# A change to a kernel

A Trainium2 kernel in raw Bass. Each change is traced through the code before it is run; then its result is given, and at the end why.

## The inputs

The reference program's inputs, by name, type and shape:

~~~text
L0_attn_x: float32 [1, 1024, 256]
L0_attn_Wqkv: float32 [256, 768]
L0_attn_bqkv: float32 [768]
L0_attn_Wo: float32 [256, 256]
L0_attn_bo: float32 [256]
L0_ffn_ln1_w: float32 [256]
L0_ffn_ln2_w: float32 [256]
L0_ffn_wq: float32 [256, 2048]
L0_ffn_wk: float32 [256, 512]
L0_ffn_wv: float32 [256, 512]
L0_ffn_wo: float32 [2048, 256]
L0_ffn_qnorm_w: float32 [2048]
L0_ffn_knorm_w: float32 [512]
L0_ffn_router_w: float32 [256, 8]
L0_ffn_router_bias: float32 [8]
L0_ffn_wg: float32 [8, 256, 128]
L0_ffn_wu: float32 [8, 256, 128]
L0_ffn_wd: float32 [8, 128, 256]
L1_attn_Wdt: float32 [256, 256]
L1_attn_bdt: float32 [256]
L1_attn_Wb: float32 [256, 256]
L1_attn_bb: float32 [256]
L1_attn_Wc: float32 [256, 256]
L1_attn_bc: float32 [256]
L1_attn_a_raw: float32 [256, 16]
L1_attn_B_base: float32 [256, 16]
L1_attn_C_base: float32 [256, 16]
L1_attn_D: float32 [256]
L1_ffn_gate_weight: float32 [32, 256]
L1_ffn_gate_up_proj: float32 [32, 192, 256]
L1_ffn_down_proj: float32 [32, 256, 96]
~~~

## The kernel

This version passes the check below. Parts that the changes do not touch are left out, as marked.

~~~python
from contextlib import ExitStack
import concourse.bass as bass
from concourse import mybir
F32 = mybir.dt.float32
F32R = mybir.dt.float32r
BF16 = mybir.dt.bfloat16
U32 = mybir.dt.uint32
ALU = mybir.AluOpType
ACT = mybir.ActivationFunctionType
X_AXIS = mybir.AxisListType.X
P = 128
S = 1024
D = 256
KD = D // P
NT = S // P
CH = 512
NC = S // CH
TC = CH // P
H1, HD1 = 16, 16
PR1 = H1 // 2
H2, KV2, DH2, RD = 16, 4, 128, 64
E1, I1, TOP1 = 8, 128, 2
E2, I2, TOP2 = 32, 96, 8
WIDTH = (I1, I2)
BLOCKS = (E1 * I1 // P, E2 * I2 // P)
THRESHOLD = 0.8
NST = 16
DT_MIN = 0.0001
MASKED = -1.0e30
PIECE = 1024
GROUPS = (0, 2, 3, 4, 5, 1)
SCAN_INPUTS = ((0, 0), (0, 2), (1, 0), (0, 1), (1, 2), (1, 1))
def weight_stream():
    out = []
    for c in range(NC):
        out += [(("wqkv", c, k), k, 3 * D) for k in range(KD)]
        out.append((("wo1", c), 2, KD * D))
    for c in range(NC):
        out += [(("w2", c, g), 3 + g, KD * CH) for g in GROUPS]
        out += [(("wo2", c, j), 9 + j, 4 * D) for j in range(KV2)]
    out += [(("moe", 0, b), 13 + b, 2 * KD * P + D) for b in range(BLOCKS[0])]
    out += [(("ssm", c, w), 21 + w, KD * D) for c, w in SCAN_INPUTS]
    out += [(("moe", 1, b), 24 + b, 2 * KD * P + D) for b in range(BLOCKS[1])]
    return out
N_PIECES = 24 + BLOCKS[1]
def spread(main, side, margin=0, phase=0.999):
    out, at = [], 0
    for n, run in enumerate(main):
        out += run
        upto = min(len(side), int((n + 1) * len(side) / (len(main) - margin) + phase))
        out += side[at:upto]
        at = upto
    return out + side[at:]
def norm_steps(stage, c):
    return [("norm", stage, c)] + [("normT", stage, c, k) for k in range(KD)]
SIDES = {(1, 0): (1, 0.0), (1, 1): (1, 0.999), (2, 0): (1, 0.999), (2, 1): (1, 0.999)}
def softmax_steps(units, blocks, side, shape):
    out, behind = [], []
    for n, u in enumerate(units):
        runs = []
        for b in blocks(u):
            runs += [[("score",) + b], behind] if runs else [[("score",) + b] + behind]
            behind = [("pv",) + b]
        out += spread(runs, side(n), *shape)
    return out + behind + side(len(units))
ALL = "all"
def tile_range(c):
    return (0, NT) if c == ALL else (TC * c, TC * c + TC)
def norm_ring(stage):
    return "T" if stage == 3 else "M"
def attention1(c):
    def maxima(g):
        out = []
        for p in (2 * g, 2 * g + 1):
            for t in range(TC * c, TC * c + TC):
                out += [("max1", c, t, p, None)] if c == 0 else [("max1", c, t, p, i) for i in (0, 1)]
            out.append(("qT1", c, p, 1))
        return out
    def side(g):
        out = [("out1", c, g - 1)] if g else []
        if g < 3:
            out += maxima(g + 1)
        if g == 2:
            out += norm_steps(0, 1) if c == 0 else norm_steps(1, 0)
        return out
    tiles = range(TC * c, TC * c + TC)
    out = [("qkv1", tiles[0])]
    for t in tiles[1:]:
        out += [("qkv1", t)] + [("kT1", t - 1, half) for half in (0, 1)]
    out += [("kT1", tiles[-1], half) for half in (0, 1)]
    out += [("qT1", c, p, 0) for p in range(PR1)]
    out += maxima(0)
    blocks = lambda g: [(c, g, sb, i) for sb in range(TC * c + TC) for i in (0, 1)]
    out += [(s[0] + "1",) + s[1:] if s[0] in ("score", "pv") else s for s in softmax_steps(range(4), blocks, side, SIDES[1, c])]
    out += [("aT1", c, k) for k in range(KD)]
    out += [("wo1", c, tp) for tp in range(TC // 2)]
    return out
def attention2(c):
    units = [(c, j, hp) for j in range(KV2) for hp in range(2)]
    def maxima(u):
        out = [("qT2", u, i) for i in (0, 1)]
        for t in range(TC * c, TC * c + TC):
            out += [("max2", u, t, None)] if c == 0 else [("max2", u, t, i) for i in (0, 1)]
        return out + [("mT2", u)]
    def side(n):
        first = [("out2", units[n - 1])] if n else []
        last = [("wo2", units[n - 1], i, tp) for tp in range(TC // 2) for i in (0, 1)] if n else []
        more = maxima(units[n + 1]) if n + 1 < len(units) else []
        if n % 2 == 0 and n + 2 < len(units):
            more = more + [("rope", c, t, units[n + 2][1]) for t in range(TC)]
        if c == NC - 1 and n == 0:
            more = more + norm_steps(2, 0) + [("router", 0, 0), ("pick", 0, 0), ("combine", 0, 0), ("combT", 0, 0)]
        half = min(len(more), 5)
        return first + more[:half] + last + more[half:]
    out = [("qkv2", c, 0, tp) for tp in range(TC // 2)]
    out.append(("rms2", c, "k"))
    keys = [("rope", c, t, "k") for t in range(TC)] + [("kT2", c, j) for j in range(KV2)]
    if c == 0:
        keys += norm_steps(1, 1)
    out += spread([[("qkv2", c, g, tp)] for g in range(2, 6) for tp in range(TC // 2)], keys)
    out.append(("rms2", c, "q"))
    out += spread([[("qkv2", c, 1, tp)] for tp in range(TC // 2)], [("rope", c, t, 0) for t in range(TC)])
    out += maxima(units[0])
    blocks = lambda u: [(u, sb) for sb in range(TC * c + TC)]
    return out + [(s[0] + "2",) + s[1:] if s[0] in ("score", "pv") else s for s in softmax_steps(units, blocks, side, SIDES[2, c])]
ACT_SLOTS, PART_SLOTS, SHARE_SLOTS = 6, 3, 4
def expert_jobs(stage):
    n, jobs = BLOCKS[stage], []
    for first, last in [(0, 3)] + [(b, b + 1) for b in range(3, n - 3)] + [(n - 3, n)]:
        jobs += [(b, c) for c in range(NC) for b in range(first, last)]
    return jobs
def experts(stage, ready, opening, closing):
    jobs, out, ready = expert_jobs(stage), [], set(ready)
    weighed = downs = 0
    def weigh(upto):
        nonlocal weighed
        while weighed < upto and jobs[weighed][1] in ready and weighed - downs < PART_SLOTS:
            out.append(("weigh", stage) + jobs[weighed])
            weighed += 1
    for i, job in enumerate(jobs):
        while any(b <= job[0] - 3 for b, _ in jobs[downs:i]):
            weigh(i)
            out.append(("down", stage) + jobs[downs])
            downs += 1
            weigh(i)
        before = weighed
        assert i - weighed < ACT_SLOTS
        out.append(("gateup", stage) + job)
        for step in opening.get(i, []):
            out.append(step)
            if step[0] == "combT":
                ready.add(step[2])
        weigh(i + 1)
        if i == len(jobs) - 1:
            out.append(("add", stage, 0))
        while downs < before and downs <= i - 2:
            out.append(("down", stage) + jobs[downs])
            downs += 1
            weigh(i + 1)
    out += [("sumT", stage, 0)] + closing
    while downs < len(jobs):
        weigh(len(jobs))
        out.append(("down", stage) + jobs[downs])
        downs += 1
    return out
def all_steps():
    out = norm_steps(0, 0) + attention1(0) + attention1(1)
    for c in range(NC):
        out += attention2(c)
    out += experts(0, [0], {0: [("norm", 2, 1)],
                            1: [("normT", 2, 1, k) for k in range(KD)] + [("router", 0, 1)],
                            2: [("pick", 0, 1), ("combine", 0, 1)], 3: [("combT", 0, 1)]},
                   [("norm", 3, 0)])
    out += [("normT", 3, 0, k) for k in range(KD)] + [("add", 0, 1), ("sumT", 0, 1), ("norm", 3, 1), ("rates",)]
    for n, (c, w) in enumerate(SCAN_INPUTS):
        out += [("proj", c, w, ob) for ob in range(KD)]
        if (c, w) == (0, 0):
            out.append(("soft", 0))
        elif (c, w) == (0, 2):
            out += [("normT", 3, 1, k) for k in range(KD)]
        elif (c, w) == (0, 1):
            out.append(("soft", 1))
    for ob in range(KD):
        out += [("scan", ob, n) for n in range(NST)] + [("y", ob)]
    out += [("yT", tp) for tp in range(NT // 2)]
    out += norm_steps(4, 0) + [("norm", 4, 1)]
    return out + experts(1, [], {1: [("normT", 4, 1, k) for k in range(KD)] + [("router", 1, ALL)],
                                 2: [("pick", 1, ALL)], 3: [("combine", 1, ALL)],
                                 4: [("share", 1, ALL)] + [("combT", 1, c) for c in range(NC)]},
                         []) + [("add", 1, 1), ("sumT", 1, 1)]
STEPS = all_steps()
RINGS = {
    "T": {"qkv1": (1, 1), "max1": (1, 1), "score1": (1, 1), "qkv2": (1, 1), "max2": (1, 1), "score2": (1, 1),
          "gateup": (1, 1), "sumT": (1, 1), "proj": (1, 1), "normT": (1, 1)},
    "M": {"normT": (1, 1), "kT1": (1, 1), "qT1": (1, 2), "out1": (1, 1), "aT1": (1, 1), "wo1": (1, 1),
          "kT2": (1, 1), "qT2": (1, 1), "mT2": (1, 1), "out2": (1, 1), "wo2": (1, 1), "router": (1, 1),
          "combT": (1, 1), "acc": (2, 1), "yT": (1, 1)},
    "O": {"o1": (1, 0), "o2": (2, 0), "y": (2, 0), "acc": (2, 1)},
}
def ring_table(ring):
    kinds = RINGS[ring]
    released, filled, n, table = [0, 0], [0, 0], 0, {}
    for step in STEPS:
# ... lines 204 to 210 left out
        elif ring == "O":
# ... lines 212 to 217 left out
            else:
                continue
        if key[0] not in kinds:
            continue
        slots, ends = kinds[key[0]]
        table[key] = []
        for _ in range(slots):
            s = n % 2
            filled[s] += ends > 0 and key[0] != "acc"
            table[key].append((s, released[s], filled[s], released[s] + ends))
            released[s] += ends
            n += 1
    return table
def ordinals():
    count, out = {}, {}
    for step in STEPS:
        count[step[0]] = count.get(step[0], 0) + 1
        out[step] = count[step[0]]
    return out
def build(nc, a, out_dram):
    tab = {r: ring_table(r) for r in RINGS}
    nth = ordinals()
    stream = weight_stream()
    mts = [st for st in STEPS if st[0] == "mT2"]
    outs = [st for st in STEPS if st[0] == "out2"]
    sums = [st for st in STEPS if st[0] == "sumT"]
    gus = [st for st in STEPS if st[0] == "gateup"]
    order = {name: n for n, (name, _, _) in enumerate(stream)}
    with ExitStack() as ctx:
        def psum(name, shape):
            return ctx.enter_context(nc.psum_tensor(name, shape, F32))
        def sb(name, shape, dt=F32):
            return ctx.enter_context(nc.sbuf_tensor(name, shape, dt))
        sems = {}
        def sem(name):
            if name not in sems:
                sems[name] = ctx.enter_context(nc.semaphore(name))
            return sems[name]
# ... lines 256 to 281 left out
        FN, RN = 17440, 16 * 1024
        fr = sb("fr", [P, FN])
        rr = sb("rr", [P, RN], F32R)
        class Carve:
            def __init__(self, base, limit):
                self.base, self.limit, self.at = base, limit, 0
            def take(self, *dims):
                n = int(np_prod(dims))
                v = self.base[:, self.at:self.at + n]
                self.at += n
                assert self.at <= self.limit, (self.at, self.limit)
                if len(dims) == 2:
                    return v.rearrange("p (a b) -> p a b", b=dims[1])
                if len(dims) == 3:
                    return v.rearrange("p (a b c) -> p a b c", b=dims[1], c=dims[2])
                return v
        def np_prod(dims):
            n = 1
            for d in dims:
                n *= d
            return n
# ... lines 303 to 312 left out
        kT1 = r.take(PR1, S)
        qT1 = r.take(H1, CH)
        f, r = Carve(fr, FN), Carve(rr, RN)
        q_tok = f.take(TC, H2, DH2)
# ... lines 317 to 330 left out
        pick = r.take(2, P)
        oTh = r.take(2, CH)
        oTl = r.take(2, CH)
        combT = qkw[:, 0]
# ... lines 335 to 369 left out
        scratch = nc.dram_tensor("share_scratch", (2, E2, S), F32).ap()
        n0 = order[("moe", 0, 0)]
        def w_slot(n):
            return n % 2 if n < n0 else (n0 % 2, (n0 + 1) % 2, 2)[(n - n0) % 3]
        def w_before(n):
            return n - 2 if n < n0 + 2 else None if n == n0 + 2 else n - 3
        def split_views(n):
            i = w_slot(n)
            return (w_hi3, w_lo3) if i == 2 else (w_hi[:, i], w_lo[:, i])
# ... lines 379 to 385 left out
        def last_down(st, c):
            return nth[[("down",) + j for j in jobs if (j[0], j[2]) == (st, c)][-1]]
        def acc_bank(c, ring_slot):
            return psM[ring_slot][:] if c else psO[:, ring_slot]
        block = ctx.enter_context(nc.Block())
        def wait_full(eng, ring, use, i=0):
            slot, _, fills, _ = tab[ring][use][i]
            eng.wait_ge(sem(f"{ring}_full{slot}"), fills)
            return slot
        def rope_part(which, t):
            if which == "k":
                return k_tok[:, t], r_k[:, t:t + 1]
            return q_tok[:, t, 4 * which:4 * which + 4], r_q[:, t:t + 1]
        def wait_read(eng, ring, use, i=0):
            slot, _, _, ends = tab[ring][use][i]
            eng.wait_ge(sem(f"{ring}_read{slot}"), ends)
        @block.sync
        def _(sp):
            def load_x(c):
                sp.dma_start(x[:, TC * c:TC * c + TC], a["x"][:, c * CH:(c + 1) * CH].rearrange("a (t p) d -> p (a t) d", p=P))\
                    .then_inc(sem(f"x_loaded{c}"), 16)
            load_x(0)
            rows, to_share = [], list(jobs)
            def spread_shares(stage, upto):
                while to_share and to_share[0][0] == stage and to_share[0][1] <= upto:
                    job = to_share.pop(0)
                    st, b, c = job
                    n, segments, _ = share_dmas[job]
                    if b == 0:
                        k = nth[("combT", st, c)]
                        wait_read(sp, "M", ("combT", st, c))
                        e_n = (E1, E2)[st]
                        sp.dma_start(scratch[st, 0:e_n, c * CH:(c + 1) * CH], combT[0:e_n]).then_inc(sem("combT_stored"), 16)
                        sp.wait_ge(sem("combT_stored"), 16 * k)
                    if n == 0:
                        wait_full(sp, "M", [k for k in STEPS if k[0] == "wo2"][-1])
                    if n >= SHARE_SLOTS:
                        sp.wait_ge(sem("weighed"), n - SHARE_SLOTS + 1)
# ... lines 424 to 426 left out
            for n, (name, at, width) in enumerate(stream):
                if n >= 2:
                    sp.wait_ge(sem("w_split"), n - 1)
                sp.dma_start(w_raw[:, n % 2, 0:width], a["weights"][at, :, 0:width]).then_inc(sem(f"w_loaded{n % 2}"), 16)
                if name[0] == "w2" and name[2] != 1:
                    g = name[2]
                    if len(rows) >= 2:
                        wait_read(sp, "T", rows[-2])
                    sp.dma_start(qkw[:, len(rows) % 2], a["qkw"][g].partition_broadcast(P)).then_inc(
                        sem(f"row_loaded{len(rows) % 2}"), 16)
                    rows.append(("qkv2", name[1], g, TC // 2 - 1))
# ... lines 438 to 455 left out
        def _(pool):
            g = nc.gpsimd
            chained = [0]
            def link(ins):
                chained[0] += 1
                ins.then_inc(sem("pool_chain"), 1)
                pool.wait_ge(sem("pool_chain"), chained[0])
# ... lines 463 to 520 left out
            for step in STEPS:
# ... lines 522 to 530 left out
                if kind == "score2":
# ... lines 532 to 537 left out
                    if sbk == 0:
                        if u == (c, 0, 0):
                            wait_full(pool, "M", ("kT2", c, KV2 - 1))
                        else:
                            wait_full(pool, "M", outs[nth[("out2", u)] - 2])
                        g.tensor_scalar(p_sum, pr, 1.0, 0.0, ALU.mult, ALU.add).then_inc(sem("p_sum"), 1)
                    else:
# ... lines 545 to 547 left out
                if kind == "weigh":
# ... lines 549 to 551 left out
                    if n > PART_SLOTS:
                        pool.wait_ge(sem("down_done"), n - PART_SLOTS)
                    g.tensor_tensor(aTl[:, s], act[:, at], aTh[:, s].bitcast(F32), ALU.subtract).then_inc(sem("act_lo"), 1)
                if kind == "scan":
                    n = nth[step]
# ... lines 557 to 567 left out
        def _(sc):
            s_ = nc.scalar
            chained = [0]
            def link(ins):
                chained[0] += 1
                ins.then_inc(sem("act_chain"), 1)
                sc.wait_ge(sem("act_chain"), chained[0])
            def full(ring, use, i=0):
                return wait_full(sc, ring, use, i)
            def read(ring, slot, ins):
                ins.then_inc(sem(f"{ring}_read{slot}"), 1)
            sc.wait_ge(sem("consts_loaded"), 16 * 7)
            roots, squares = 0, 0
            for step in STEPS:
# ... lines 582 to 628 left out
                elif kind == "out1":
# ... lines 630 to 632 left out
                    if nth[step] > 1:
                        wait_full(sc, "M", ("out1", c, g - 1) if g else ("out1", c - 1, 3))
                    s_.activation(o1_T, psO[:, o], ACT.Copy).then_inc(sem("o1_out"), 1)
                elif kind == "aT1":
# ... lines 637 to 656 left out
                    sc.wait_ge(sem("r_ready"), nth[("rms2", c, "k" if which == "k" else "q")])
                    tok, r_ = rope_part(which, t)
                    s_.activation(tok[:, :, RD:DH2], tok[:, :, RD:DH2], ACT.Copy, scale=r_).then_inc(sem("pass_scaled"), 1)
# ... lines 660 to 663 left out
                elif kind == "qT2":
                    u, i = step[1], step[2]
                    m = full("M", step)
                    n = nth[("mT2", u)]
                    s_.activation(qTh[:, n % 2, i], psM[m][:], ACT.Copy).then_inc(sem("qT2_hi"), 1)
                elif kind == "mT2":
                    m = full("M", step)
# ... lines 671 to 680 left out
                elif kind == "out2":
# ... lines 682 to 685 left out
                    if n > 1:
                        wait_full(sc, "M", ("wo2", outs[n - 2][1], 1, 1))
                    s_.activation(oTh, psO[:], ACT.Copy).then_inc(sem("oTh_ready"), 1)
                elif kind == "router":
# ... lines 690 to 711 left out
                elif kind == "weigh":
# ... lines 713 to 715 left out
                    if n > PART_SLOTS:
                        sc.wait_ge(sem("down_done"), n - PART_SLOTS)
                    s_.activation(aTh[:, s], act[:, at], ACT.Copy).then_inc(sem("act_hi"), 1)
                elif kind == "add":
                    _, st, c = step
# ... lines 721 to 751 left out
        def _(ve):
            v = nc.vector
            chained = [0]
            def link(ins):
                chained[0] += 1
                ins.then_inc(sem("dve_chain"), 1)
                ve.wait_ge(sem("dve_chain"), chained[0])
            def full(ring, use, i=0):
                return wait_full(ve, ring, use, i)
            def read(ring, slot, ins):
                ins.then_inc(sem(f"{ring}_read{slot}"), 1)
            def stats(src, c):
                for i in range(TC):
                    v_ins = v.bn_stats(bn6[:, i], src(i))
                link(v_ins)
                for i in range(TC):
                    v_ins = v.bn_aggr(mv[:, i], bn6[:, i])
                link(v_ins)
            roots = 0
            def root():
                nonlocal roots
                roots += 1
                ve.wait_ge(sem("root_ready"), roots)
                link(v.reciprocal(rs[:, 2, :], rs[:, 1, :]))
            def layernorm(c, dst):
                stats(lambda i: x[:, TC * c + i], c)
                v.tensor_scalar(rs[:, 0, :], mv[:, :, 1], 1e-5, None, ALU.add).then_inc(sem("var_ready"), 1)
                root()
                for i in range(TC):
                    ins = v.tensor_scalar(dst(i), x[:, TC * c + i], mv[:, i, 0:1], rs[:, 2, i:i + 1],
                                          ALU.subtract, ALU.mult)
                return ins
            def rmsnorm(c):
                stats(lambda i: xn[:, TC * c + i], c)
                link(v.tensor_tensor(rs[:, 1, :], mv[:, :, 0], mv[:, :, 0], ALU.mult))
                v.scalar_tensor_tensor(rs[:, 0, :], rs[:, 1, :], 1e-6, mv[:, :, 1], ALU.add, ALU.add)\
                    .then_inc(sem("var_ready"), 1)
                root()
                for i in range(TC):
                    ins = v.tensor_scalar(normed[:, i], xn[:, TC * c + i], rs[:, 2, i:i + 1], None, ALU.mult)
                return ins
            v.memset(psO[:], 0.0).then_inc(sem("psO_clear"), 1)
            early = 6
            v.memset(qT1[:, 0:early].bitcast(F32), 0.0).then_inc(sem("qT1_clear"), 1)
            ve.wait_ge(sem("x_loaded0"), 16)
            for step in STEPS:
                kind = step[0]
                if kind == "norm":
# ... lines 800 to 804 left out
                    elif st == 2:
                        for i in (0, 1):
                            wait_read(ve, "M", ("wo2", (c, KV2 - 1, 1), i, TC // 2 - 1))
                    elif st == 3:
                        wait_read(ve, "T", ("sumT", 0, c))
                    elif st == 4:
                        wait_read(ve, "M", ("yT", NT // 2 - 1))
                    if st in (0, 3, 4):
                        layernorm(c, lambda i: normed[:, i]).then_inc(sem("normed_ready"), 1)
                    elif st == 1:
                        link(layernorm(c, lambda i: xn[:, TC * c + i]))
# ... lines 816 to 822 left out
                elif kind == "normT":
# ... lines 824 to 834 left out
                    if step == ("normT", 0, 0, KD - 1):
                        v.memset(qT1[:, early:].bitcast(F32), 0.0).then_inc(sem("qT1_clear"), 1)
                elif kind == "qkv1":
                    t = step[1]
# ... lines 839 to 857 left out
                    read("M", m, v.tensor_copy(qT1[64:P, 2 * p + 1, :], psM[m][64:P, :]))
# ... lines 859 to 869 left out
                elif kind == "out1":
# ... lines 871 to 873 left out
                    if nth[step] > 1:
                        wait_read(ve, "M", ("out1", c, g - 1) if g else ("out1", c - 1, 3))
                    link(v.reciprocal(den1, o4[:, :, :, HD1]))
                    read("M", m, v.tensor_tensor(a_tok.rearrange("p t (h d) -> p t h d", d=HD1)[:, :, 4 * g:4 * g + 4],
# ... lines 878 to 883 left out
                    read("M", m, v.tensor_tensor(xTl[:, k, c * CH:(c + 1) * CH], psM[m][:],
                                         xTh[:, k, c * CH:(c + 1) * CH].bitcast(F32), ALU.subtract))
# ... lines 886 to 893 left out
                    read("M", m, v.tensor_tensor(x[:, t:t + 2], x[:, t:t + 2], psM[m][:].rearrange("p (a b) -> p a b", b=D), ALU.add))
# ... lines 895 to 909 left out
                elif kind == "rms2":
# ... lines 911 to 920 left out
                        v.reciprocal(r_k[:], ms[:, 1, :]).then_inc(sem("r_ready"), 1)
                    else:
                        link(v.reciprocal(r_q[:], ms[:, 1, :]))
                        v.tensor_scalar(r_q[:], r_q[:], DH2 ** -0.5, None, ALU.mult).then_inc(sem("r_ready"), 1)
                    ve.wait_ge(sem("r_ready"), nth[step])
                elif kind == "rope":
# ... lines 927 to 931 left out
                    HR = RD // 2
# ... lines 933 to 948 left out
                    read("M", m, v.tensor_tensor(kTl[:, j, cols], psM[m][:], kTh[:, j, cols].bitcast(F32), ALU.subtract))
                elif kind == "qT2":
                    u, i = step[1], step[2]
                    m = full("M", step)
                    n = nth[("mT2", u)]
                    ve.wait_ge(sem("qT2_hi"), nth[step])
                    read("M", m, v.tensor_tensor(qTl[:, n % 2, i], psM[m][:], qTh[:, n % 2, i].bitcast(F32), ALU.subtract))
                elif kind == "max2":
                    _, u, t, i = step
                    s = full("T", step)
                    if t == TC * u[0] and i in (None, 0):
                        if nth[("mT2", u)] == 1:
                            ve.wait_ge(sem("pick_ready"), 1)
                        else:
                            wait_full(ve, "M", mts[nth[("mT2", u)] - 2])
                    w = (t + 1) * P
                    if i is None:
# ... lines 966 to 969 left out
                elif kind == "out2":
# ... lines 971 to 975 left out
                    if n > 1:
                        for tp in range(TC // 2):
                            wait_read(ve, "M", ("wo2", outs[n - 2][1], 1, tp))
                    read("M", m, v.reciprocal(rden[:], psM[m][:, 0:2 * TC].rearrange("p (a b) -> p a b", b=TC)))
                elif kind == "wo2":
                    _, u, i, tp = step
                    m = full("M", step)
                    wait_read(ve, "M", ("out2", u))
                    if i or u[1] or u[2]:
                        wait_read(ve, "M", ("wo2", u, 0, tp) if i else ("wo2", outs[nth[("out2", u)] - 2][1], 1, tp))
                    for b in (0, 1):
                        t = 2 * tp + b
# ... lines 988 to 1000 left out
                        read("M", m, v.tensor_tensor(logits[:], lg, tok1[:].unsqueeze(2).to_broadcast([P, NT, E2]), ALU.subtract))
# ... lines 1002 to 1066 left out
                elif kind == "weigh":
# ... lines 1068 to 1071 left out
                    wait_read(ve, "T", ("gateup",) + step[1:])
                    v.tensor_tensor(act[:, at], act[:, at], share[:, job % SHARE_SLOTS], ALU.mult).then_inc(sem("weighed"), 1)
                elif kind == "add":
                    _, st, c = step
# ... lines 1076 to 1086 left out
                elif kind == "rates":
                    ve.wait_ge(sem("rate_exp"), 1)
                    v.tensor_tensor(bc_s[:], mats[:, 1], mats[:, 2], ALU.mult).then_inc(sem("bc_ready"), 1)
                    v.tensor_scalar(sp_s[:, 2], sp_s[:, 1], 1.0, None, ALU.add).then_inc(sem("rate_one"), 1)
                    ve.wait_ge(sem("rate_one"), 1)
                    link(v.scalar_tensor_tensor(sp_s[:, 1], sp_s[:, 2], -1.0, sp_s[:, 1], ALU.add, ALU.subtract))
# ... lines 1093 to 1111 left out
                elif kind == "soft":
                    c = step[1]
                    cols = slice(c * CH, (c + 1) * CH)
                    ve.wait_ge(sem("sp_exp"), c + 1)
                    v.tensor_scalar(sp_c, sp_b, 1.0, None, ALU.add).then_inc(sem("sp_one"), 1)
                    ve.wait_ge(sem("sp_one"), c + 1)
                    link(v.scalar_tensor_tensor(sp_b, sp_c, -1.0, sp_b, ALU.add, ALU.subtract))
# ... lines 1119 to 1141 left out
                    read("M", m, v.tensor_tensor(x[:, 2 * tp:2 * tp + 2], x[:, 2 * tp:2 * tp + 2],
                                         psM[m][:].rearrange("p (a b) -> p a b", b=D), ALU.add))
        @block.tensor
        def _(pe):
            mm = nc.tensor.matmul
            tr = nc.tensor.transpose
            def take(ring, key, i=0):
                slot, releases, _, _ = tab[ring][key][i]
                if releases:
                    pe.wait_ge(sem(f"{ring}_read{slot}"), releases)
                return slot
            def filled(ring, slot, ins):
                ins.then_inc(sem(f"{ring}_full{slot}"), 1)
            def weights(name):
                n = order[name]
                pe.wait_ge(sem("w_split"), n + 1)
                return split_views(n)
            def three(out, hi, lo, rhi, rlo, start=True, stop=True):
                mm(out, hi, rlo, start=start, stop=False)
                mm(out, lo, rhi, start=False, stop=False)
                return mm(out, hi, rhi, start=False, stop=stop)
            pe.wait_ge(sem("ident_ready"), 1)
            pe.wait_ge(sem("psO_clear"), 1)
            for step in STEPS:
# ... lines 1166 to 1175 left out
                elif kind == "qkv1":
# ... lines 1177 to 1182 left out
                    for k in range(KD):
                        hi, lo = wk[k]
                        for b, (a0, a1) in enumerate(((0, CH), (CH, 3 * D))):
                            ins = three(psT[s][:, b, 0:a1 - a0], xTh[:, k, tc], xTl[:, k, tc], hi[:, a0:a1], lo[:, a0:a1],
                                        start=k == 0, stop=k == KD - 1)
                        if k == KD - 1:
                            filled("T", s, ins)
                elif kind == "kT1":
                    t, half = step[1], step[2]
                    pe.wait_ge(sem("stack_lo"), t + 1)
                    m = take("M", step)
                    ks = k_stack.rearrange("p h e -> p (h e)")
                    for j in range(4):
                        a0 = (4 * half + j) * P
                        ins = tr(psM[m][:, j * P:(j + 1) * P], ks[:, a0:a0 + P], ident[:])
                    filled("M", m, ins)
                elif kind == "qT1":
                    _, c, p, again = step
                    pe.wait_ge(sem("stack_lo"), TC * (c + 1))
                    if again:
                        for use in [k for k in tab["T"] if k[0] == "max1" and k[1] == c and k[3] == p][-2:]:
                            wait_read(pe, "T", use)
                    m = take("M", step)
# ... lines 1206 to 1208 left out
                    filled("M", m, ins)
                elif kind == "max1":
                    _, c, t, p, i = step
                    for half in (0, 1):
                        wait_read(pe, "M", ("kT1", TC * c + TC - 1, half))
                    wait_read(pe, "M", ("qT1", c, p, 0))
                    if nth[step] == 1:
                        pe.wait_ge(sem("consts_ready"), 1)
# ... lines 1217 to 1219 left out
                    for b in (0, 1):
                        if i is None:
                            h, a0, a1 = 2 * p + b, 0, w
                        else:
                            h, a0, a1 = 2 * p + i, b * CH, min(w, b * CH + CH)
                        last = a1 == w
                        ins = mm(psT[s][:, b, 0:a1 - a0], qT1[:, h, tc], kT1[:, p, a0:a1], start=True, stop=not last)
                        if last:
                            ins = mm(psT[s][:, b, a1 - a0 - P:a1 - a0], ident_b[:], mask_q[:], start=False, stop=True)
                    filled("T", s, ins)
                elif kind == "score1":
                    _, c, g, sbk, i = step
                    p = 2 * g + i
                    wait_read(pe, "M", ("qT1", c, p, 1))
                    s = take("T", step)
                    diag_block = sbk >= TC * c
                    off = max(0, sbk - TC * c) * P
                    for b in (0, 1):
                        ins = mm(psT[s][:, b, off:CH], kT1[:, p, sbk * P:(sbk + 1) * P], qT1[:, 2 * p + b, off:CH],
                                 start=True, stop=not diag_block)
                        if diag_block:
                            ins = mm(psT[s][:, b, off:off + P], ident_b[:], mask_k[:], start=False, stop=True)
                    filled("T", s, ins)
                elif kind == "pv1":
# ... lines 1244 to 1246 left out
                    o = tab["O"][("o1", c, g)][0][0]
                    if sbk == 0 and i == 0 and nth[("out1", c, g)] > 2:
                        pe.wait_ge(sem("o1_out"), nth[("out1", c, g)] - 2)
                    off = max(0, sbk - TC * c) * P
                    for b in (0, 1):
# ... lines 1252 to 1255 left out
                    ins.then_inc(sem("pv1_done"), 1)
                elif kind == "out1":
                    _, c, g = step
                    pe.wait_ge(sem("o1_out"), nth[step])
# ... lines 1260 to 1263 left out
                elif kind == "aT1":
                    _, c, k = step
                    for g in range(4):
                        wait_read(pe, "M", ("out1", c, g))
                    m = take("M", step)
                    for i in range(TC):
                        ins = tr(psM[m][:, i * P:(i + 1) * P], a_tok[:, i, k * P:(k + 1) * P], ident[:])
                    filled("M", m, ins)
                elif kind == "wo1":
                    _, c, tp = step
                    for k in range(KD):
                        wait_read(pe, "M", ("aT1", c, k))
                    hi, lo = weights(("wo1", c))
                    m = take("M", step)
                    for i in (0, 1):
                        for k in range(KD):
                            tc = slice((TC * c + 2 * tp + i) * P, (TC * c + 2 * tp + i + 1) * P)
                            ins = three(psM[m][:, i * D:(i + 1) * D], xTh[:, k, tc], xTl[:, k, tc],
                                        hi[:, k * D:(k + 1) * D], lo[:, k * D:(k + 1) * D], start=k == 0, stop=k == KD - 1)
                    filled("M", m, ins)
                elif kind == "qkv2":
                    _, c, g, tp = step
                    wait_read(pe, "M", ("normT", 1, c, KD - 1))
                    hi, lo = weights(("w2", c, g))
                    s = take("T", step)
                    for i in (0, 1):
                        t = TC * c + 2 * tp + i
                        tc = slice(t * P, (t + 1) * P)
                        for k in range(KD):
                            ins = three(psT[s][:, i], xTh[:, k, tc], xTl[:, k, tc], hi[:, k * CH:(k + 1) * CH],
                                        lo[:, k * CH:(k + 1) * CH], start=k == 0, stop=k == KD - 1)
                    filled("T", s, ins)
                elif kind == "kT2":
                    _, c, j = step
                    pe.wait_ge(sem("roped"), nth[("rope", c, TC - 1, "k")])
                    pe.wait_ge(sem("pass_scaled"), nth[("rope", c, TC - 1, "k")])
                    m = take("M", step)
                    for i in range(TC):
                        ins = tr(psM[m][:, i * P:(i + 1) * P], k_tok[:, i, j], ident[:])
                    filled("M", m, ins)
                elif kind == "qT2":
                    u, i = step[1], step[2]
                    c, j, hp = u
                    pe.wait_ge(sem("roped"), nth[("rope", c, TC - 1, j)])
                    pe.wait_ge(sem("pass_scaled"), nth[("rope", c, TC - 1, j)])
                    m = take("M", step)
                    for t in range(TC):
                        ins = tr(psM[m][:, t * P:(t + 1) * P], q_tok[:, t, 4 * j + 2 * hp + i], ident[:])
                    filled("M", m, ins)
                elif kind == "max2":
                    _, u, t, i = step
                    c, j, hp = u
                    for h in (0, 1):
                        wait_read(pe, "M", ("qT2", u, h))
                    wait_read(pe, "M", ("kT2", c, KV2 - 2))
                    wait_read(pe, "M", ("kT2", c, KV2 - 1))
                    s = take("T", step)
                    n = nth[("mT2", u)]
                    tc = slice((t % TC) * P, (t % TC + 1) * P)
                    w = (t + 1) * P
                    for b in (0, 1):
                        if i is None:
                            h, a0, a1 = b, 0, w
                        else:
                            h, a0, a1 = i, b * CH, min(w, b * CH + CH)
                        last = a1 == w
                        ins = mm(psT[s][:, b, 0:a1 - a0], qTh[:, n % 2, h, tc], kTh[:, j, a0:a1], start=True, stop=not last)
                        if last:
                            ins = mm(psT[s][:, b, a1 - a0 - P:a1 - a0], ident_b[:], mask_q[:], start=False, stop=True)
                    filled("T", s, ins)
                elif kind == "mT2":
                    u = step[1]
                    keys = [k for k in tab["T"] if k[0] == "max2" and k[1] == u][-2:]
                    for key in keys:
                        wait_read(pe, "T", key)
                    m = take("M", step)
                    for i in range(TC):
                        ins = tr(psM[m][:, i * P:(i + 1) * P], neg_max[:, i], ident[:])
                    filled("M", m, ins)
                elif kind == "score2":
                    _, u, sbk = step
                    c, j, hp = u
                    n = nth[("mT2", u)]
                    wait_read(pe, "M", ("mT2", u))
                    s = take("T", step)
                    diag_block = sbk >= TC * c
                    off = max(0, sbk - TC * c) * P
                    kb = slice(sbk * P, (sbk + 1) * P)
                    for b in (0, 1):
                        out = psT[s][:, b, off:CH]
                        three(out, kTh[:, j, kb], kTl[:, j, kb], qTh[:, n % 2, b, off:CH], qTl[:, n % 2, b, off:CH], stop=False)
                        ins = mm(out, pick[:, b], negmT[:, n % 2, off:CH], start=False, stop=not diag_block)
                        if diag_block:
                            ins = mm(psT[s][:, b, off:off + P], ident_b[:], mask_k[:], start=False, stop=True)
                    filled("T", s, ins)
                elif kind == "pv2":
                    _, u, sbk = step
                    c, j, hp = u
                    n = nth[step]
                    wait_read(pe, "T", ("score2",) + step[1:])
                    for tp in (0, 1):
                        wait_read(pe, "T", ("qkv2", c, 1, tp))
                    if sbk == 0:
                        if nth[("out2", u)] > 1:
                            pe.wait_ge(sem("oT_ready"), nth[("out2", u)] - 1)
                        else:
                            pe.wait_ge(sem("o1_out"), 4 * NC)
                    off = max(0, sbk - TC * c) * P
                    for b in (0, 1):
                        ins = mm(psO[:, b, off:CH], v_tok[:, sbk, j * DH2:(j + 1) * DH2], probs[:, n % 2, b, off:CH],
                                 start=sbk == 0, stop=sbk == TC * c + TC - 1)
                    ins.then_inc(sem("pv2_done"), 1)
                elif kind == "out2":
                    u = step[1]
                    c = u[0]
                    pe.wait_ge(sem("p_sum"), nth[("score2", u, TC * c + TC - 1)])
                    m = take("M", step)
                    for i in (0, 1):
                        for t in range(TC):
                            at = i * TC + t
                            ins = mm(psM[m][:, at:at + 1], p_sum[:, i, t * P:(t + 1) * P], ones[:, 0:1], start=True, stop=True)
                    filled("M", m, ins)
                elif kind == "wo2":
                    _, u, i, tp = step
                    c, j, hp = u
                    pe.wait_ge(sem("oT_ready"), nth[("out2", u)])
                    hi, lo = weights(("wo2", c, j))
                    m = take("M", step)
                    w = slice((2 * hp + i) * D, (2 * hp + i + 1) * D)
                    for b in (0, 1):
                        tc = slice((2 * tp + b) * P, (2 * tp + b + 1) * P)
                        ins = three(psM[m][:, b * D:(b + 1) * D], oTh[:, i, tc], oTl[:, i, tc], hi[:, w], lo[:, w])
                    filled("M", m, ins)
                elif kind == "router":
                    _, st, c = step
                    e_n = (E1, E2)[st]
# ... lines 1400 to 1409 left out
                    filled("M", m, ins)
                elif kind == "combT":
                    _, st, c = step
                    e_n = (E1, E2)[st]
                    pe.wait_ge(sem("comb_ready"), nth[("combine", st, c)] if st == 0 else 3)
                    m = take("M", step)
                    for i in range(TC):
# ... lines 1417 to 1449 left out
                elif kind == "sumT":
# ... lines 1451 to 1454 left out
                    for t in range(TC):
                        for k in range(KD):
                            at = (t % 2) * D + k * P
                            ins = tr(psT[s][:, t // 2, at:at + P], accT[:, k, t * P:(t + 1) * P], ident[:])
                    filled("T", s, ins)
                elif kind == "proj":
# ... lines 1461 to 1494 left out
def rope_tables():
    import numpy as np
    pos = np.arange(S, dtype=np.float32)
    inv = (1.0 / np.float32(1000000.0) ** (np.arange(0, RD, 2, dtype=np.float32) / RD)).astype(np.float32)
    ang = (pos[:, None] * inv[None, :]).astype(np.float32)
    cos, sin = np.cos(ang), np.sin(ang)
    def lay(t):
        return np.ascontiguousarray(t.astype(np.float32).reshape(NT, P, RD).transpose(1, 0, 2))
    return lay(np.concatenate([cos, cos], 1)), lay(np.concatenate([-sin, sin], 1))
INS = ["rw", "x", "weights", "bqkv", "bo", "lnw", "qkw", "cos", "sin", "rbias", "vecs", "mats"]
def kernel(**inputs):
# ... lines 1506 to 1508 left out
    from concourse.bass_utils import run_bass_kernel_spmd as run
    w = {k: np.asarray(v) for k, v in inputs.items()}
    def blocks(m):
        return m.reshape(-1, P, m.shape[-1]).transpose(1, 0, 2)
    def cols(vec):
        return vec.reshape(KD, P).T
    packed = np.zeros((N_PIECES, P, PIECE), np.float32)
    def put(n, *parts):
        at = 0
        for part in parts:
            part = part.reshape(part.shape[0], -1)
            packed[n, :part.shape[0], at:at + part.shape[1]] = part
            at += part.shape[1]
    for k in range(KD):
        put(k, w["L0_attn_Wqkv"][k * P:(k + 1) * P])
    put(2, blocks(w["L0_attn_Wo"]))
    put(3, blocks(w["L0_ffn_wk"]))
    put(4, blocks(w["L0_ffn_wv"]))
    for g in range(4):
        put(5 + g, blocks(w["L0_ffn_wq"][:, g * CH:(g + 1) * CH]))
    for j in range(KV2):
        put(9 + j, blocks(w["L0_ffn_wo"][j * 4 * DH2:(j + 1) * 4 * DH2]))
    for b in range(BLOCKS[0]):
        gu = np.stack([blocks(w["L0_ffn_wg"][b]), blocks(w["L0_ffn_wu"][b])], 2)
        put(13 + b, gu, w["L0_ffn_wd"][b])
    for n, name in enumerate(("Wdt", "Wb", "Wc")):
        put(21 + n, blocks(w["L1_attn_" + name]))
    gate_rows = w["L1_ffn_gate_up_proj"][:, :I2].reshape(E2 * I2, D)
    up_rows = w["L1_ffn_gate_up_proj"][:, I2:].reshape(E2 * I2, D)
    down_rows = w["L1_ffn_down_proj"].transpose(0, 2, 1).reshape(E2 * I2, D)
    for b in range(BLOCKS[1]):
        rows = slice(b * P, (b + 1) * P)
        put(24 + b, np.stack([blocks(gate_rows[rows].T), blocks(up_rows[rows].T)], 2), down_rows[rows])
    one = np.ones(D, np.float32)
    norms = [one, w["L0_ffn_ln1_w"], w["L0_ffn_ln2_w"], one, one]
# ... lines 1544 to 1546 left out
    vecs = np.stack([cols(w["L1_attn_" + n]) for n in ("bdt", "bb", "bc", "D")], 1)
    mats = np.stack([blocks(w["L1_attn_" + n]).reshape(P, -1) for n in ("a_raw", "B_base", "C_base")], 1)
    arrays = {
        "rw": np.concatenate([blocks(w["L0_ffn_router_w"]), blocks(w["L1_ffn_gate_weight"].T)], 2),
# ... lines 1551 to 1556 left out
    aps = {n: nc.dram_tensor(n + "_dram", arrays[n].shape, mb.dt.from_np(arrays[n].dtype), kind="ExternalInput").ap()
           for n in INS}
    out = nc.dram_tensor("out_dram", (1, S, D), mb.dt.float32, kind="ExternalOutput").ap()
# ... lines 1560 to 1563 left out
~~~

## The check

Each version is built for the chip and then run in the instruction-level simulator with its race detector on. The run must end, and the outputs must be finite and agree with the reference within bounds. A version can fail by a data race, a semaphore race, a deadlock, NaN or inf, wrong values, a read of memory that it has not written, or a refusal by the build. The simulator fills memory that was never written with NaN and refuses most reads of bytes that still belong to an earlier tile.

## Change 1, to the kernel above

~~~diff
--- before.py
+++ after.py
@@ -43,45 +43,62 @@
     out += [(("moe", 1, b), 24 + b, 2 * KD * P + D) for b in range(BLOCKS[1])]
     return out
 N_PIECES = 24 + BLOCKS[1]
-def spread(main, side, margin=0, phase=0.999):
+def spread(main, side):
     out, at = [], 0
     for n, run in enumerate(main):
         out += run
-        upto = min(len(side), int((n + 1) * len(side) / (len(main) - margin) + phase))
+        upto = -(-(n + 1) * len(side) // len(main))
         out += side[at:upto]
         at = upto
     return out + side[at:]
 def norm_steps(stage, c):
     return [("norm", stage, c)] + [("normT", stage, c, k) for k in range(KD)]
-SIDES = {(1, 0): (1, 0.0), (1, 1): (1, 0.999), (2, 0): (1, 0.999), (2, 1): (1, 0.999)}
-def softmax_steps(units, blocks, side, shape):
+def softmax_steps(units, blocks, side, early=lambda n: []):
     out, behind = [], []
     for n, u in enumerate(units):
-        runs = []
-        for b in blocks(u):
-            runs += [[("score",) + b], behind] if runs else [[("score",) + b] + behind]
+        extra = dict(side(n))
+        for k, b in enumerate(blocks(u)):
+            out.append(("score",) + b)
+            out += extra.pop((k, 0), []) if k else early(n)
+            out += behind + extra.pop((k, 1), [])
             behind = [("pv",) + b]
-        out += spread(runs, side(n), *shape)
-    return out + behind + side(len(units))
+        assert not extra, extra
+    return out + behind + [step for steps in side(len(units)).values() for step in steps]
+def place(*pairs):
+    out = {}
+    for steps, places in pairs:
+        assert len(steps) == len(places), (steps, places)
+        for step, at in zip(steps, places):
+            out.setdefault(at, []).append(step)
+    return out
 ALL = "all"
 def tile_range(c):
     return (0, NT) if c == ALL else (TC * c, TC * c + TC)
 def norm_ring(stage):
     return "T" if stage == 3 else "M"
 def attention1(c):
-    def maxima(g):
+    def maxima(p):
         out = []
-        for p in (2 * g, 2 * g + 1):
-            for t in range(TC * c, TC * c + TC):
-                out += [("max1", c, t, p, None)] if c == 0 else [("max1", c, t, p, i) for i in (0, 1)]
-            out.append(("qT1", c, p, 1))
+        for t in range(TC * c, TC * c + TC):
+            out += [("max1", c, t, p, None)] if c == 0 else [("max1", c, t, p, i) for i in (0, 1)]
         return out
     def side(g):
-        out = [("out1", c, g - 1)] if g else []
+        out = place(([("out1", c, g - 1)] if g else [], [(0, 1)] if g else []))
         if g < 3:
-            out += maxima(g + 1)
+            if c == 0:
+                first, again, second, last = [(0, 1), (1, 0), (2, 0), (2, 1)], (3, 1), [(3, 0), (4, 0), (4, 1), (5, 0)], (6, 1)
+            else:
+                first, again = [(0, 1)] + [(k, 0) for k in range(1, 8)], (8, 1)
+                second, last = [(8, 0), (9, 0), (10, 0), (10, 1), (11, 0), (12, 0), (12, 1), (13, 0)], (14, 1)
+            pairs = (2 * g + 2, 2 * g + 3)
+            more = place((maxima(pairs[0]), first), ([("qT1", c, pairs[0], 1)], [again]),
+                         (maxima(pairs[1]), second), ([("qT1", c, pairs[1], 1)], [last]))
+        else:
+            more = {}
         if g == 2:
-            out += norm_steps(0, 1) if c == 0 else norm_steps(1, 0)
+            more.setdefault((7, 1), []).extend(norm_steps(0, 1) if c == 0 else norm_steps(1, 0))
+        for at, steps in more.items():
+            out.setdefault(at, []).extend(steps)
         return out
     tiles = range(TC * c, TC * c + TC)
     out = [("qkv1", tiles[0])]
@@ -89,29 +106,36 @@
         out += [("qkv1", t)] + [("kT1", t - 1, half) for half in (0, 1)]
     out += [("kT1", tiles[-1], half) for half in (0, 1)]
     out += [("qT1", c, p, 0) for p in range(PR1)]
-    out += maxima(0)
+    for p in (0, 1):
+        out += maxima(p) + [("qT1", c, p, 1)]
     blocks = lambda g: [(c, g, sb, i) for sb in range(TC * c + TC) for i in (0, 1)]
-    out += [(s[0] + "1",) + s[1:] if s[0] in ("score", "pv") else s for s in softmax_steps(range(4), blocks, side, SIDES[1, c])]
+    out += [(s[0] + "1",) + s[1:] if s[0] in ("score", "pv") else s for s in softmax_steps(range(4), blocks, side)]
     out += [("aT1", c, k) for k in range(KD)]
     out += [("wo1", c, tp) for tp in range(TC // 2)]
     return out
 def attention2(c):
     units = [(c, j, hp) for j in range(KV2) for hp in range(2)]
     def maxima(u):
-        out = [("qT2", u, i) for i in (0, 1)]
+        out = []
         for t in range(TC * c, TC * c + TC):
             out += [("max2", u, t, None)] if c == 0 else [("max2", u, t, i) for i in (0, 1)]
-        return out + [("mT2", u)]
+        return out
     def side(n):
-        first = [("out2", units[n - 1])] if n else []
-        last = [("wo2", units[n - 1], i, tp) for tp in range(TC // 2) for i in (0, 1)] if n else []
-        more = maxima(units[n + 1]) if n + 1 < len(units) else []
+        parts = []
+        if n:
+            wo = [("wo2", units[n - 1], i, tp) for tp in range(TC // 2) for i in (0, 1)]
+            places = [(2, 1), (2, 1), (3, 0), (3, 1)] if c == 0 else [(2, 1), (3, 1), (4, 1), (5, 1)]
+            parts += [([("out2", units[n - 1])], [(0, 1)]), (wo, places)]
+        if n + 1 < len(units):
+            places = [(0, 1), (1, 0), (1, 1), (2, 0)] if c == 0 else [(0, 1), (1, 0), (1, 1), (2, 0), (3, 0), (4, 0), (5, 0), (6, 0)]
+            parts += [(maxima(units[n + 1]), places), ([("mT2", units[n + 1])], [(3, 0) if c == 0 else (7, 0)])]
         if n % 2 == 0 and n + 2 < len(units):
-            more = more + [("rope", c, t, units[n + 2][1]) for t in range(TC)]
+            places = [(2, 0), (2, 1), (3, 0), (3, 1)] if c == 0 else [(3, 0), (4, 0), (5, 0), (6, 0)]
+            parts.append(([("rope", c, t, units[n + 2][1]) for t in range(TC)], places))
         if c == NC - 1 and n == 0:
-            more = more + norm_steps(2, 0) + [("router", 0, 0), ("pick", 0, 0), ("combine", 0, 0), ("combT", 0, 0)]
-        half = min(len(more), 5)
-        return first + more[:half] + last + more[half:]
+            parts.append((norm_steps(2, 0) + [("router", 0, 0), ("pick", 0, 0), ("combine", 0, 0), ("combT", 0, 0)],
+                          [(1, 1), (2, 1), (3, 1), (4, 1), (5, 1), (6, 1), (7, 1)]))
+        return place(*parts)
     out = [("qkv2", c, 0, tp) for tp in range(TC // 2)]
     out.append(("rms2", c, "k"))
     keys = [("rope", c, t, "k") for t in range(TC)] + [("kT2", c, j) for j in range(KV2)]
@@ -120,9 +144,10 @@
     out += spread([[("qkv2", c, g, tp)] for g in range(2, 6) for tp in range(TC // 2)], keys)
     out.append(("rms2", c, "q"))
     out += spread([[("qkv2", c, 1, tp)] for tp in range(TC // 2)], [("rope", c, t, 0) for t in range(TC)])
-    out += maxima(units[0])
+    out += [("qT2", units[0], i) for i in (0, 1)] + maxima(units[0]) + [("mT2", units[0])]
+    early = lambda n: [("qT2", units[n + 1], i) for i in (0, 1)] if n + 1 < len(units) else []
     blocks = lambda u: [(u, sb) for sb in range(TC * c + TC)]
-    return out + [(s[0] + "2",) + s[1:] if s[0] in ("score", "pv") else s for s in softmax_steps(units, blocks, side, SIDES[2, c])]
+    return out + [(s[0] + "2",) + s[1:] if s[0] in ("score", "pv") else s for s in softmax_steps(units, blocks, side, early)]
 ACT_SLOTS, PART_SLOTS, SHARE_SLOTS = 6, 3, 4
 def expert_jobs(stage):
     n, jobs = BLOCKS[stage], []
@@ -1313,8 +1338,7 @@
                 elif kind == "max2":
                     _, u, t, i = step
                     c, j, hp = u
-                    for h in (0, 1):
-                        wait_read(pe, "M", ("qT2", u, h))
+                    pe.wait_ge(sem("qT2_hi"), nth[("qT2", u, 1)])
                     wait_read(pe, "M", ("kT2", c, KV2 - 2))
                     wait_read(pe, "M", ("kT2", c, KV2 - 1))
                     s = take("T", step)
@@ -1345,6 +1369,8 @@
                     c, j, hp = u
                     n = nth[("mT2", u)]
                     wait_read(pe, "M", ("mT2", u))
+                    for i in (0, 1):
+                        wait_read(pe, "M", ("qT2", u, i))
                     s = take("T", step)
                     diag_block = sbk >= TC * c
                     off = max(0, sbk - TC * c) * P
~~~

### Trace

1. Hunks in order.
 - `spread`: loses `margin`/`phase` and uses a ceiling division.
 - `softmax_steps`: places side steps by explicit `(k, 0)`/`(k, 1)` keys and takes an `early` hook. `place` is new.
 - `attention1`: `maxima` is per head pair, and `max1`, `qT1 ... 1`, `out1` and `norm_steps` get fixed places (rings T, M, O).
 - `attention2`: `qT2` moves to just after `score2(u, 0)`, and `max2`, `mT2`, `wo2`, `rope`, norm and router get fixed places.
 - PE `max2`: waits on `qT2_hi` instead of two M reads.
 - PE `score2`: gains the two M reads of `qT2`.
 - No buffer, bank or shape changes.

2. Do the `place` lengths match, and are all keys consumed?
 - `attention1`, c=0: 8 blocks (k 0..7). Each pair has 4 `max1` steps for 4 places, and the largest key is (7,1).
 - `attention1`, c=1: 16 blocks. Each pair has 8 steps; `first` has 1+7=8 places and `second` has 8. The largest key is (14,1).
 - `attention2`, c=0: 4 blocks, 4 `max2`, `mT2` at (3,0), 4 `wo2`, 4 ropes, largest key (3,1).
 - `attention2`, c=1: 8 blocks, 8 `max2`, `mT2` at (7,0). At n=0 there are 3 norm steps plus 4 others, 7 places, the last at (7,1).
 - No side uses (0,0), which the loop would replace by `early(n)`. `assert not extra` holds.
 - The trailing `side(len(units))` gives `out2`, then four `wo2`, in insertion order.

3. Is every dependency still earlier in `STEPS`?
 - Unit n opens as score(u,0), `qT2` of unit n+1, pv of the last block of n-1, `out2` of n-1, first `max2`.
 - `qT2` of n+1 needs its rope. Ropes for j+1 are issued in even unit n by (3,1) or (6,0), and the first use is `early(n+1)`.
 - `mT2` of n+1 ends at (3,0)/(7,0), before the next unit's score.
 - `wo2` order is (0,0),(1,0),(0,1),(1,1), so `("wo2", ..., 1, 1)` is still last, as the ACT wait in `out2` assumes.
 - These orders hold.

4. Can the forward wait on Pool now close a cycle? Pool at `score2` block 0 waits `wait_full(pool, "M", outs[...-2])`, the previous `out2`, which is later in `STEPS`.
 - Between them PE now has two `qT2` steps and the pv.
 - `qT2` needs M slots, released by earlier ACT and DVE work. Its ACT copy waits only M full, and its DVE subtract waits `qT2_hi`.
 - pv2 needs the T read of score2. The previous `out2` needs `p_sum` of the prior unit's last block, which Pool has already passed.
 - No printed line in that stretch waits for the blocked Pool instruction, so PE reaches `out2`.

5. Does the weaker `max2` wait suffice? `max2` reads `qTh[:, n % 2, h, tc]`, `kTh` and the masks, never `qTl`.
 - `qTh` is written by ACT with `.then_inc(sem("qT2_hi"), 1)`, one per `qT2`, and `nth[("qT2", u, 1)]` counts the same steps. For the second unit the value is 4 and all four increments come from one FIFO engine.
 - Both heads are covered.

6. Who now protects `qTl`? It is written by the DVE subtract that releases M. `score2` is its reader and waits `wait_read(pe, "M", ("qT2", u, i))` for both i. The table gives cumulative counts per slot, and `take` prevents reuse of that slot before release. The read after write is ordered.

7. Does the early `qT2` overwrite a live half? Unit n+1 writes half (n+1)%2, last read by unit n-1's `score2`.
 - PE issued those matmuls before `score2(u, 0)` and before the transposes. The Trainium skill's TensorE page states that matmuls complete in program order, and a transpose is a matmul.
 - So M full on the `qT2` transpose implies those reads ended. The same argument covers `negmT` and `qTl`.

8. `neg_max` has one copy. DVE's first `max2` of a unit waits full of the previous `mT2`, which sits at (3,0)/(7,0) of the previous unit. That overwrite is closed too.

9. `mT2` waits only the last two `max2` reads. Can both lie in one T slot, leaving the other slot open?
 - c=0, with score 0 in slot a: max b, score a, max b, max a, score b, max a, score b. The last two are both a.
 - The slot b maxima were released before score 2 could `take` b on PE. For c=1 the b maxima at (0,1) and (1,0) are likewise passed by score 2.
 - Both slots are covered.

10. Same question for `qT1 ... 1`.
 - c=0: the first pair ends b, a. In the second pair the last two are b; its slot a uses at (3,0),(4,0) are passed by score 5's take.
 - c=1: the first pair is all b. The second pair ends with (12,1),(13,0) in b, and the slot a uses are passed by score 13.
 - So PE has seen every maximum before the transposes.

11. In both chunks the second pair's first `max1` now precedes the first pair's `qT1 ... 1` ((3,0) before (3,1); (8,0) before (8,1)). Could it overwrite the first pair's maxima? The DVE `max1` body and the `qT1` transposes are left out. The printed `stack_lo` wait covers the whole chunk and destinations are indexed by p, but the layout of the maxima is unseen. On the PE side, `max1` of a pair reads only its own `qT1[:, h, tc]`, so no printed line conflicts.

12. In chunk 1, `norm_steps(1, 0)` sits at (7,1), ahead of the second pair's maxima, where it used to follow all of them. It writes `xn`, `normed` and chunk 0 of `xT`. Chunk 0 of `xT` was last read by `wo1` of chunk 0, earlier on PE. Where `xn` and `normed` lie is left out, but norm steps already run beside both attention layouts.

13. Norm 2 and the router in unit 0 of chunk 1 now mix with `max2`, and `combT` follows at (7,1). They use ring M, counted from `STEPS`. `combT = qkw[:, 0]` follows all `qkv2` reads. `wo2` of chunk 0, which norm 2 waits for, is complete in order.

14. `spread` gives the ceiling for 8 keys over 8 runs, 11 over 8 and 4 over 2; all keys are emitted, and no remaining caller passes the removed arguments.

15. Weighing: no printed line gives a fault. The riskiest new access is `max2` reading `qTh` before DVE has finished with `qT2`; `pe.wait_ge(sem("qT2_hi"), nth[("qT2", u, 1)])` closes it, with `qTl` guarded in `score2`. Residual risk lies in the unseen `max1` storage and norm buffers. The forecast is a pass.

Verdict before the run: it passes the check (chance of passing: 83 in 100).

### Result

The version passed the check.

## Why change 1 passed

A near version failed with a data race:

~~~text
RaceCondition: Single-core race (core 0)
READ(fr) without proper synchronization with prior op WRITE(fr) which is Activation instruction #259, but this READ is only synchronized with Activation instructions through #258.
Prior Instruction I-1921 : ACT Activation wait:S[r_ready]>=2 out=[dt.float32@fr_set+576:[[17440, 128], [128, 4], [1, 64]]] in=[dt.float32@fr_set+576:[[17440, 128], [128, 4], [1, 64]], 0, dt.float32@r_q_set:[[4, 128], [1, 1]], 0] func=ActivationFunctionType.Copy  update:S[pass_scaled]++1
[cut]
~~~

From that version to this one (the hunks that bear on the fault; 4 others are left out):

~~~diff
--- before.py
+++ after.py
@@ -104,17 +120,21 @@
         for t in range(TC * c, TC * c + TC):
             out += [("max2", u, t, None)] if c == 0 else [("max2", u, t, i) for i in (0, 1)]
-        return out + [("mT2", u)]
+        return out
     def side(n):
-        first = [("out2", units[n - 1])] if n else []
-        last = [("wo2", units[n - 1], i, tp) for tp in range(TC // 2) for i in (0, 1)] if n else []
-        more = maxima(units[n + 1]) if n + 1 < len(units) else []
+        parts = []
+        if n:
+            wo = [("wo2", units[n - 1], i, tp) for tp in range(TC // 2) for i in (0, 1)]
+            places = [(2, 1), (2, 1), (3, 0), (3, 1)] if c == 0 else [(2, 1), (3, 1), (4, 1), (5, 1)]
+            parts += [([("out2", units[n - 1])], [(0, 1)]), (wo, places)]
+        if n + 1 < len(units):
+            places = [(0, 1), (1, 0), (1, 1), (2, 0)] if c == 0 else [(0, 1), (1, 0), (1, 1), (2, 0), (3, 0), (4, 0), (5, 0), (6, 0)]
+            parts += [(maxima(units[n + 1]), places), ([("mT2", units[n + 1])], [(3, 0) if c == 0 else (7, 0)])]
         if n % 2 == 0 and n + 2 < len(units):
-            for t in range(TC):
-                at = -1 - 2 * t if c else -1 - t
-                more[at] = [more[at], ("rope", c, t, units[n + 2][1])]
+            places = [(2, 0), (2, 1), (3, 0), (3, 1)] if c == 0 else [(3, 0), (4, 0), (5, 0), (6, 0)]
+            parts.append(([("rope", c, t, units[n + 2][1]) for t in range(TC)], places))
         if c == NC - 1 and n == 0:
-            more = more + norm_steps(2, 0) + [("router", 0, 0), ("pick", 0, 0), ("combine", 0, 0), ("combT", 0, 0)]
-        half = min(len(more), 5)
-        return first + more[:half] + last + more[half:]
+            parts.append((norm_steps(2, 0) + [("router", 0, 0), ("pick", 0, 0), ("combine", 0, 0), ("combT", 0, 0)],
+                          [(1, 1), (2, 1), (3, 1), (4, 1), (5, 1), (6, 1), (7, 1)]))
+        return place(*parts)
     out = [("qkv2", c, 0, tp) for tp in range(TC // 2)]
     out.append(("rms2", c, "k"))
~~~

The easiest place to break is the order of the `rope` steps. PE's `qT2` waits only for `nth[("rope", c, TC - 1, j)]` on `roped` and `pass_scaled`, so that count covers all four tiles only if tile `TC - 1` comes last in `STEPS`. The code sets this rule. `for t in range(TC)` with the rising `places` `[(2, 0), (2, 1), (3, 0), (3, 1)]` (c=0) or `[(3, 0), (4, 0), (5, 0), (6, 0)]` (c=1) keeps it.

The near version attached tile t at `-1 - t` (`-1 - 2 * t` when c is 1), so t=3 came first and t=0 last. PE's wait was then met after the first rope. The message's write starts at 576 = 4*128 + 64. `q_tok` is the first carve of `fr`, so this is tile 0, heads 4 to 7, columns from `RD`: the t=0, j=1 `pass_scaled` activation. It waits `S[r_ready]>=2`, the count of the chunk-0 q `rms2`.

The reader is cut from the message. It is likely the `qT2` transpose of tile 0, placed by `early` right after the next unit's first score. #258 is likely the ACT work of `mT2`, which directly precedes that rope.

On a chip. No chip run of this version is shown, and a pass in the simulator leaves that open.

The trace in hindsight. The forecast was right. Recounted: the place lengths (step 2), the slot sequences (steps 9 and 10), the 8, 11 and 4 keys (step 14) and the `qT2_hi` value 4 (step 5).

Step 3 comes closest to the deciding point: "Ropes for j+1 are issued in even unit n by (3,1) or (6,0)". It checks that they precede `early(n+1)`, but never that tile `TC - 1` is last, which the count in PE's wait needs. Step 15 names `max2` reading `qTh` instead.

Steps 11 and 12 rested on left-out `max1` storage and norm buffers, and step 4 partly on unprinted Pool lines. The result settles these for the simulator only.

To carry over. When a change reorders steps whose wait uses the ordinal of one named member, such as `nth[("rope", c, TC - 1, j)]`, check that this member is still the last of its group in issue order.
